# Scratch buffer for the output stage of the third (relation-typed) layer

A Trainium2 kernel in raw Bass, reviewed for correctness before it was run.

## The reference

~~~python
import numpy as np
import jax
import jax.numpy as jnp
def _softmax(x, axis=-1):
    return jax.nn.softmax(x, axis=axis)
def _gelu(x):
    return jax.nn.gelu(x, approximate=True)
def _silu(x):
    return jax.nn.silu(x)
def _sigmoid(x):
    return jax.nn.sigmoid(x)
def _layernorm(x, axis=-1, eps=1e-05):
    m = jnp.mean(x, axis=axis, keepdims=True)
    v = jnp.var(x, axis=axis, keepdims=True)
    return (x - m) / jnp.sqrt(v + eps)
def _scatter_add(tgt, idx, src, axis=0):
    return tgt.at[idx].add(src)
def _segment_sum(src, seg, n):
    return jax.ops.segment_sum(src, seg, n)
kernel_name = 'mk_gnn_preln_d2_gnn_r8_b230d1'
def setup_inputs(seed: int=0):
    np.random.seed(seed)
    _w = jnp.asarray
    def _rec_inputs():
        import jax
        import jax.numpy as jnp
        _gk = jax.random.key(seed)
        x = 7.22e-05 + 1 * jax.random.normal(jax.random.fold_in(_gk, 1), (6250, 256), jnp.float32)
        src = jax.random.randint(jax.random.fold_in(_gk, 2), (100000,), 0, 6250, jnp.int32)
        dst = jax.random.randint(jax.random.fold_in(_gk, 3), (100000,), 0, 6250, jnp.int32)
        _o = jnp.argsort(dst, stable=True)
        src = src[_o]
        dst = dst[_o]
        edge_type_64 = jax.random.randint(jax.random.fold_in(_gk, 12), (100000,), 0, 64, jnp.int32)
        return (x, src, dst, edge_type_64)
    x, src, dst, edge_type_64 = _rec_inputs()
    def _L0_gnn_setup():
        import jax, jax.numpy as jnp
        import numpy as np
        import math
        N = 4096
        E = N * 16
        D = 256
        H = 8
        DH = 32
        TD = H * DH
        FFN = 1024
        L = 2
        EPS = 1e-05
        def _layernorm(x, g, b):
            mu = jnp.mean(x, axis=-1, keepdims=True)
            var = jnp.mean(jnp.square(x - mu), axis=-1, keepdims=True)
            return (x - mu) * jax.lax.rsqrt(var + EPS) * g + b
        key = jax.random.key(seed)
        ks = jax.random.split(key, 16)
        w = lambda k, *s: jax.random.normal(k, s, dtype=jnp.float32) * 0.02
        return {'x': jax.random.normal(ks[0], (N, D), dtype=jnp.float32), 'edge_index': jax.random.randint(ks[1], (2, E), 0, N, dtype=jnp.int64).astype(jnp.int32), 'w_in': w(ks[2], D, D), 'b_in': jnp.zeros((D,), jnp.float32), 'ln1_g': jnp.ones((L, D), jnp.float32), 'ln1_b': jnp.zeros((L, D), jnp.float32), 'ln2_g': jnp.ones((L, D), jnp.float32), 'ln2_b': jnp.zeros((L, D), jnp.float32), 'wq': w(ks[3], L, D, TD), 'bq': jnp.zeros((L, TD), jnp.float32), 'wk': w(ks[4], L, D, TD), 'bk': jnp.zeros((L, TD), jnp.float32), 'wv': w(ks[5], L, D, TD), 'bv': jnp.zeros((L, TD), jnp.float32), 'wo': w(ks[6], L, TD, D), 'bo': jnp.zeros((L, D), jnp.float32), 'w1': w(ks[7], L, D, FFN), 'b1': jnp.zeros((L, FFN), jnp.float32), 'w2': w(ks[8], L, FFN, D), 'b2': jnp.zeros((L, D), jnp.float32)}
    _L0_gnn_all = _L0_gnn_setup()
    _L0_gnn_in = {k: v for k, v in _L0_gnn_all.items() if k in ('w_in', 'b_in', 'ln1_g', 'ln1_b', 'ln2_g', 'ln2_b', 'wq', 'bq', 'wk', 'bk', 'wv', 'bv', 'wo', 'bo', 'w1', 'b1', 'w2', 'b2')}
    del _L0_gnn_all
    def _L1_gnn_setup():
        import jax, jax.numpy as jnp
        import numpy as np
        N_NODES = 6250
        N_EDGES = 62500
        IN_DIM = 256
        HID = 64
        HEADS = 4
        N_REL = 64
        key = jax.random.key(seed)
        ks = jax.random.split(key, 16)
        s = 0.02
        return {'node_features': jax.random.normal(ks[0], (N_NODES, IN_DIM), jnp.float32), 'edge_index': jax.random.randint(ks[1], (2, N_EDGES), 0, N_NODES, jnp.int32), 'edge_relations': jax.random.randint(ks[2], (N_EDGES,), 0, N_REL, jnp.int32), 'query_emb': jax.random.normal(ks[3], (IN_DIM,), jnp.float32), 'Wq': jax.random.normal(ks[4], (IN_DIM, HID * HEADS), jnp.float32) * s, 'bq': jnp.zeros((HID * HEADS,), jnp.float32), 'Wk': jax.random.normal(ks[5], (IN_DIM, HID * HEADS), jnp.float32) * s, 'bk': jnp.zeros((HID * HEADS,), jnp.float32), 'Wv': jax.random.normal(ks[6], (IN_DIM, HID * HEADS), jnp.float32) * s, 'bv': jnp.zeros((HID * HEADS,), jnp.float32), 'rel_w': jax.random.normal(ks[7], (N_REL, HID), jnp.float32) * s, 'Wo': jax.random.normal(ks[8], (HID * HEADS, IN_DIM), jnp.float32) * s, 'bo': jnp.zeros((IN_DIM,), jnp.float32), 'gamma': jnp.ones((IN_DIM,), jnp.float32), 'beta': jnp.zeros((IN_DIM,), jnp.float32)}
    _L1_gnn_all = _L1_gnn_setup()
    _L1_gnn_in = {k: v for k, v in _L1_gnn_all.items() if k in ('query_emb', 'Wq', 'bq', 'Wk', 'bk', 'Wv', 'bv', 'rel_w', 'Wo', 'bo', 'gamma', 'beta')}
    del _L1_gnn_all
    return {'x': x, 'src': src, 'dst': dst, 'edge_type_64': edge_type_64, 'L0_gnn_w_in': _L0_gnn_in['w_in'], 'L0_gnn_b_in': _L0_gnn_in['b_in'], 'L0_gnn_ln1_g': _L0_gnn_in['ln1_g'], 'L0_gnn_ln1_b': _L0_gnn_in['ln1_b'], 'L0_gnn_ln2_g': _L0_gnn_in['ln2_g'], 'L0_gnn_ln2_b': _L0_gnn_in['ln2_b'], 'L0_gnn_wq': _L0_gnn_in['wq'], 'L0_gnn_bq': _L0_gnn_in['bq'], 'L0_gnn_wk': _L0_gnn_in['wk'], 'L0_gnn_bk': _L0_gnn_in['bk'], 'L0_gnn_wv': _L0_gnn_in['wv'], 'L0_gnn_bv': _L0_gnn_in['bv'], 'L0_gnn_wo': _L0_gnn_in['wo'], 'L0_gnn_bo': _L0_gnn_in['bo'], 'L0_gnn_w1': _L0_gnn_in['w1'], 'L0_gnn_b1': _L0_gnn_in['b1'], 'L0_gnn_w2': _L0_gnn_in['w2'], 'L0_gnn_b2': _L0_gnn_in['b2'], 'L1_gnn_query_emb': _L1_gnn_in['query_emb'], 'L1_gnn_Wq': _L1_gnn_in['Wq'], 'L1_gnn_bq': _L1_gnn_in['bq'], 'L1_gnn_Wk': _L1_gnn_in['Wk'], 'L1_gnn_bk': _L1_gnn_in['bk'], 'L1_gnn_Wv': _L1_gnn_in['Wv'], 'L1_gnn_bv': _L1_gnn_in['bv'], 'L1_gnn_rel_w': _L1_gnn_in['rel_w'], 'L1_gnn_Wo': _L1_gnn_in['Wo'], 'L1_gnn_bo': _L1_gnn_in['bo'], 'L1_gnn_gamma': _L1_gnn_in['gamma'], 'L1_gnn_beta': _L1_gnn_in['beta']}
def reference(x, src, dst, edge_type_64, L0_gnn_w_in, L0_gnn_b_in, L0_gnn_ln1_g, L0_gnn_ln1_b, L0_gnn_ln2_g, L0_gnn_ln2_b, L0_gnn_wq, L0_gnn_bq, L0_gnn_wk, L0_gnn_bk, L0_gnn_wv, L0_gnn_bv, L0_gnn_wo, L0_gnn_bo, L0_gnn_w1, L0_gnn_b1, L0_gnn_w2, L0_gnn_b2, L1_gnn_query_emb, L1_gnn_Wq, L1_gnn_bq, L1_gnn_Wk, L1_gnn_bk, L1_gnn_Wv, L1_gnn_bv, L1_gnn_rel_w, L1_gnn_Wo, L1_gnn_bo, L1_gnn_gamma, L1_gnn_beta):
    import jax
    import jax.numpy as jnp
    def _L0_gnn_ref(x, edge_index, w_in, b_in, ln1_g, ln1_b, ln2_g, ln2_b, wq, bq, wk, bk, wv, bv, wo, bo, w1, b1, w2, b2):
        import jax, jax.numpy as jnp
        import numpy as np
        import math
        N = 4096
        E = N * 16
        D = 256
        H = 8
        DH = 32
        TD = H * DH
        FFN = 1024
        L = 2
        EPS = 1e-05
        def _layernorm(x, g, b):
            mu = jnp.mean(x, axis=-1, keepdims=True)
            var = jnp.mean(jnp.square(x - mu), axis=-1, keepdims=True)
            return (x - mu) * jax.lax.rsqrt(var + EPS) * g + b
        n = x.shape[0]
        src0, dst0 = (edge_index[0], edge_index[1])
        deg = jax.ops.segment_sum(jnp.ones_like(src0, jnp.float32), dst0, num_segments=n)
        ar = jnp.arange(n, dtype=src0.dtype)
        src = jnp.concatenate([src0, ar])
        dst = jnp.concatenate([dst0, ar])
        h = x @ w_in + b_in
        scale = 1.0 / math.sqrt(DH)
        for l in range(L):
            xn = _layernorm(h, ln1_g[l], ln1_b[l])
            q = (xn @ wq[l] + bq[l]).reshape(n, H, DH)
            k = (xn @ wk[l] + bk[l]).reshape(n, H, DH)
            v = (xn @ wv[l] + bv[l]).reshape(n, H, DH)
            scores = jnp.einsum('ehd,ehd->eh', q[dst], k[src]) * scale
            m = jax.ops.segment_max(scores, dst, num_segments=n)
            ex = jnp.exp(scores - m[dst])
            z = jax.ops.segment_sum(ex, dst, num_segments=n)
            attn = ex / z[dst]
            agg = jax.ops.segment_sum(attn[:, :, None] * v[src], dst, num_segments=n)
            agg = jnp.where((deg > 0)[:, None, None], agg, 0.0)
            h = h + agg.reshape(n, TD) @ wo[l] + bo[l] * jnp.where(deg > 0, 1.0, 1.0)[:, None] * 0 + agg.reshape(n, TD) @ wo[l] * 0
            h = h - agg.reshape(n, TD) @ wo[l]
            h = h + (agg.reshape(n, TD) @ wo[l] + bo[l]) - bo[l] * 0
            xn2 = _layernorm(h, ln2_g[l], ln2_b[l])
            ffn = jax.nn.gelu(xn2 @ w1[l] + b1[l], approximate=False) @ w2[l] + b2[l]
            h = h + ffn
        return h
    def _L1_gnn_ref(node_features, edge_index, edge_relations, query_emb, Wq, bq, Wk, bk, Wv, bv, rel_w, Wo, bo, gamma, beta):
        import jax, jax.numpy as jnp
        import numpy as np
        N_NODES = 6250
        N_EDGES = 62500
        IN_DIM = 256
        HID = 64
        HEADS = 4
        N_REL = 64
        N = node_features.shape[0]
        D = rel_w.shape[1]
        H = Wq.shape[1] // D
        enh = node_features + 0.1 * query_emb[None, :]
        Q = (enh @ Wq + bq).reshape(N, H, D)
        K = (enh @ Wk + bk).reshape(N, H, D)
        V = (enh @ Wv + bv).reshape(N, H, D)
        src, dst = (edge_index[0], edge_index[1])
        rel = rel_w[edge_relations]
        mod_k = K[src] + 0.2 * rel[:, None, :]
        scores = jnp.einsum('ehd,ehd->eh', Q[dst], mod_k) / D ** 0.5
        seg_max = jax.ops.segment_max(scores, dst, num_segments=N)
        ex = jnp.exp(scores - seg_max[dst])
        denom = jax.ops.segment_sum(ex, dst, num_segments=N)
        w = ex / denom[dst]
        agg = jax.ops.segment_sum(w[:, :, None] * V[src], dst, num_segments=N)
        deg = jax.ops.segment_sum(jnp.ones((src.shape[0],), jnp.float32), dst, num_segments=N)
        msgs = jnp.where(deg[:, None, None] > 0, agg, V)
        out = msgs.reshape(N, H * D) @ Wo + bo
        x = out + node_features
        mu = jnp.mean(x, axis=-1, keepdims=True)
        var = jnp.var(x, axis=-1, keepdims=True)
        return (x - mu) / jnp.sqrt(var + 1e-05) * gamma + beta
    edge_index = jnp.stack([src, dst])
    h = jnp.maximum(_layernorm(x, axis=-1), 0.0)
    x = x + _L0_gnn_ref(h, edge_index, L0_gnn_w_in, L0_gnn_b_in, L0_gnn_ln1_g, L0_gnn_ln1_b, L0_gnn_ln2_g, L0_gnn_ln2_b, L0_gnn_wq, L0_gnn_bq, L0_gnn_wk, L0_gnn_bk, L0_gnn_wv, L0_gnn_bv, L0_gnn_wo, L0_gnn_bo, L0_gnn_w1, L0_gnn_b1, L0_gnn_w2, L0_gnn_b2)
    h = jnp.maximum(_layernorm(x, axis=-1), 0.0)
    x = x + _L1_gnn_ref(h, edge_index, edge_type_64, L1_gnn_query_emb, L1_gnn_Wq, L1_gnn_bq, L1_gnn_Wk, L1_gnn_bk, L1_gnn_Wv, L1_gnn_bv, L1_gnn_rel_w, L1_gnn_Wo, L1_gnn_bo, L1_gnn_gamma, L1_gnn_beta)
    return x
_drawn_inputs = setup_inputs
def setup_inputs(seed=0):
    import zlib
    import numpy as np
    out = dict(_drawn_inputs(seed))
    spreads = {'L0_gnn_b_in': (0.0, 0.1),
     'L0_gnn_ln1_g': (1.0, 0.6),
     'L0_gnn_ln1_b': (0.0, 0.484),
     'L0_gnn_ln2_g': (1.0, 0.2),
     'L0_gnn_ln2_b': (0.0, 0.424),
     'L0_gnn_bq': (0.0, 0.8),
     'L0_gnn_bk': (0.0, 2.0),
     'L0_gnn_bv': (0.0, 0.1),
     'L0_gnn_bo': (0.0, 0.1),
     'L0_gnn_b1': (0.0, 0.1),
     'L0_gnn_b2': (0.0, 0.1),
     'L1_gnn_bq': (0.0, 2.0),
     'L1_gnn_bk': (0.0, 2.0),
     'L1_gnn_bv': (0.0, 0.295),
     'L1_gnn_bo': (0.0, 0.1),
     'L1_gnn_gamma': (1.0, 0.2),
     'L1_gnn_beta': (0.0, 0.1)}
    factors = {'L0_gnn_wq': 8.0,
     'L0_gnn_wk': 8.0,
     'L1_gnn_query_emb': 7.698,
     'L1_gnn_Wq': 8.0,
     'L1_gnn_Wk': 8.0,
     'L1_gnn_rel_w': 200.0}
    for name, (base, spread) in spreads.items():
        noise = np.random.default_rng([zlib.crc32(name.encode()), seed]).standard_normal(out[name].shape)
        drawn = base * np.exp(spread * noise) if base else spread * noise
        out[name] = jnp.asarray(drawn.astype(out[name].dtype))
    for name, factor in factors.items():
        out[name] = (out[name] * factor).astype(out[name].dtype)
    return out
~~~

## The kernel before

This version failed with a data race:

~~~text
RaceCondition: Single-core race (core 0)
WRITE(h1) without proper synchronization with prior op READ(h1) which is DVE instruction #7180, but this WRITE is only synchronized with DVE instructions through #7179.
Prior Instruction I-12471 : DVE TensorTensor wait:S[outx]>=48 out=[dt.float32@rec_out_set+1280:[[2560, 128], [1, 256]]] in=[dt.float32@xna_set:[[256, 128], [1, 256]], dt.float32@h1_set:[[256, 128], [1, 256]]] op=AluOpType.add  update:S[recq]++1
Current Instruction I-12473 : DVE TensorTensor wait:S[w]>=49 out=[dt.float32@h1_set:[[256, 128], [1, 256]]] in=[dt.float32@rec_in_set+768:[[5120, 128], [1, 256]], dt.float32@ps_w_set:[[512, 128], [1, 256]]] op=AluOpType.add  update:S[residual]++1
~~~

Parts that the change does not touch are left out, as marked.

~~~python
from contextlib import ExitStack, nullcontext
import numpy as np
import concourse.bass as bass
from concourse import mybir
F32 = mybir.dt.float32
I32 = mybir.dt.int32
BF16 = mybir.dt.bfloat16
ALU = mybir.AluOpType
ACT = mybir.ActivationFunctionType
AX_X = mybir.AxisListType.X
P = 128
N = 6250
E = 100000
D = 256
F = 1024
NB = -(-N // P)
NPAD = NB * P
KD = D // P
KF = F // P
EP = -(-E // P)
EPAD = EP * P
CH = 4
CPS = 6
W = CH * CPS
KMAX = NB + E // W
HB = 17
NHB = EP // HB // 2
TYPES = 64
CLASSES = 64
SKIP = 8191
BIG = 3e38
EPS = 1e-5
REC = 5 * D
assert EP == HB * NHB * 2 and NB == 49
HEADS = [8, 8, 4]
RING = 4
SETTLED = []
DEPTH = 3
SCATTER_LAG = 4
# ... lines 40 to 64 left out
def build(nc, x, src, dst, edge_type_64, w, out):
    with ExitStack() as ctx:
        def sb(name, shape, dt=F32):
            return ctx.enter_context(nc.sbuf_tensor(name, shape, dt))
        def pb(name, shape, dt=F32):
            return ctx.enter_context(nc.psum_tensor(name, shape, dt))
        def sem(name):
            return ctx.enter_context(nc.semaphore(name))
        def dram(name, shape, dt=F32):
            return nc.dram_tensor(name, shape, dt).ap()
# ... lines 75 to 119 left out
        gamma = sb("gamma", [P, D])
        beta = sb("beta", [P, D])
        rel = sb("rel", [P, 2 * TYPES])
        rel_rest = sb("rel_rest", [P, 2 * TYPES])
# ... lines 124 to 144 left out
        aggT = sb("aggT", [P, KD, P])
        h1 = sb("h1", [P, D])
        xna = sb("xna", [P, D])
        xnaT = sb("xnaT", [P, KD, P])
        xnb = sb("xnb", [P, D])
        xnbT = sb("xnbT", [P, KD, P])
        bns = sb("bns", [P, 2, 6])
# ... lines 152 to 170 left out
        EW = EP + W
# ... lines 172 to 195 left out
        GR = 7
        GC = CLASSES * NB // GR
# ... lines 198 to 223 left out
        loads = [
# ... lines 225 to 229 left out
            (gamma[:], w["L1_gnn_gamma"].rearrange("(a n) -> a n", a=1).broadcast_to([P, D])),
            (beta[:], w["L1_gnn_beta"].rearrange("(a n) -> a n", a=1).broadcast_to([P, D])),
            (rel[0:TYPES, 0:TYPES], w["L1_gnn_rel_w"]),
            (rel[TYPES:2 * TYPES, TYPES:2 * TYPES], w["L1_gnn_rel_w"]),
# ... lines 234 to 253 left out
        with nc.Block() as block:
            @block.sync
            def _(sp):
# ... lines 257 to 260 left out
                sp.wait_ge(t_step, 1)
                for to, of in loads:
                    sp.dma_start(to, of, allow_slow_non_contiguous=True).then_inc(t_w, 16)
                with sp.Fori(0, NHB) as i:
                    for u in range(2):
# ... lines 266 to 332 left out
            def _(dve):
# ... lines 334 to 351 left out
                nc.vector.tensor_scalar(cls_iota, iota_f[:, 0:CLASSES], -float(CLASSES - 1), None,
                                        ALU.add).then_inc(t_oh, 1)
                dve.wait_ge(t_ld, 16)
                nc.vector.tensor_scalar(lo_i, dst_i, P - 1, None, ALU.bitwise_and)
# ... lines 356 to 375 left out
                step(nc.vector.tensor_copy(total, ps_big[:, 1, 0:NB]))
                step(nc.vector.tensor_tensor_scan(total_in, total, running[:, 0:NB], 0.0, ALU.add, ALU.add))
                step(nc.vector.tensor_tensor(first, total_in, total, ALU.subtract))
                step(nc.vector.tensor_tensor(first, first, ps_big[:, 0, 0:NB], ALU.add))
                step(nc.vector.tensor_scalar(cls, deg, float(CLASSES - 1), -1.0, ALU.min, ALU.mult))
                member_v = member.rearrange("p (c b) -> p c b", b=NB)
# ... lines 382 to 390 left out
                step(nc.vector.tensor_tensor(before, before, count, ALU.subtract))
                step(nc.vector.tensor_tensor_scan(running, count, running, 0.0, ALU.add, ALU.add))
                step(nc.vector.tensor_tensor(before, before, running, ALU.add))
                step(nc.vector.tensor_tensor(before, before, member, ALU.mult))
                step(nc.vector.tensor_reduce(rank_f, before.rearrange("p (c b) -> p b c", b=NB), AX_X, ALU.add))
                nc.vector.tensor_copy(payload[:, :, 1], first)
                nc.vector.tensor_copy(payload[:, :, 2], deg)
# ... lines 398 to 405 left out
                step(nc.vector.tensor_reduce(b0[:, 0:1], ps_t[0:NB, 0, :], AX_X, ALU.max))
                def ceil_div(to, of, by):
                    step(nc.vector.tensor_scalar(b0[:, 1:2], of, (by - 1) / 2, 1.0 / by, ALU.add, ALU.mult))
                    step(nc.vector.tensor_scalar(b0[:, 1:2], b0[:, 1:2], 8388608.0, None, ALU.add))
                    step(nc.vector.tensor_scalar(b0[:, 1:2], b0[:, 1:2], 8388608.0, None, ALU.subtract))
                    step(nc.vector.tensor_scalar(to, b0[:, 1:2], 1.0, None, ALU.max))
                ceil_div(b0[:, 2:3], b0[:, 0:1], CH)
                ceil_div(b0[:, 3:4], b0[:, 2:3], CPS)
                step(nc.vector.tensor_scalar(b0[:, 4:5], b0[:, 3:4], -1.0, -float(CPS), ALU.add, ALU.mult))
                step(nc.vector.tensor_tensor(b0[:, 4:5], b0[:, 4:5], b0[:, 2:3], ALU.add))
                nc.vector.nop().then_inc(t_cn, 1)
                dve.wait_ge(t_cs, 1)
# ... lines 418 to 447 left out
        def scales(step, n, done):
            step(nc.vector.reciprocal(rs[:, n, 0:1], sd[:, n:n + 1]))
            nc.vector.tensor_scalar(rs[:, n, 1:2], mv[:, n, 0:1], rs[:, n, 0:1], -1.0, ALU.mult,
                                    ALU.mult).then_inc(done, 1)
        def transposes(to, of, done):
            for c in range(KD):
                mm = nc.tensor.transpose(to[:, c, :], of[:, c * P:(c + 1) * P], ident[:])
            mm.then_inc(done, 1)
        def project(to, ofT, wt, row, cols=(0, D)):
            a, z = cols
            nc.tensor.matmul(to, ones_row[:], row[:, a:z], start=True, stop=False)
            for c in range(KD):
                mm = nc.tensor.matmul(to, ofT[:, c, :], wt[:, c, a:z], start=False, stop=(c == KD - 1))
            return mm
        def project_qkv(l, ofT, done):
# ... lines 463 to 482 left out
        with nc.Block() as block:
# ... lines 484 to 531 left out
            def _(dve):
                def part_a(b):
# ... lines 534 to 553 left out
                    def slots():
                        with dve.Fori(0, earlier + 1) as j:
# ... lines 556 to 566 left out
                            chain(nc.vector.scalar_tensor_tensor(out=index_f[:], in0=window[:, 0:W],
                                                                 scalar=-float(SKIP), in1=valid[:], op0=ALU.add,
                                                                 op1=ALU.mult))
                            chain(nc.vector.tensor_scalar(flat(idx[:, one(k % 2), :]), index_f[:], float(SKIP), None,
                                                          ALU.add))
                            nc.vector.tensor_scalar(round_at[:, 0:1], round_at[:, 0:1], float(W), None, ALU.add)
                            nc.vector.tensor_scalar(round_at[:, 1:2], round_at[:, 1:2], -float(W), None,
                                                    ALU.add).then_inc(p_slot, 1)
                            dve.wait_ge(p_slot, k + 1)
                            settle(dve)
# ... lines 577 to 608 left out
            def _(act):
                def part_a(b):
                    def normed():
                        par = b % 2
                        xr = flat(rec_in[:, one(par), 0:D])
                        act.wait_ge(p_rsa, b + 1)
                        nc.scalar.activation(xna[:], xr, ACT.Relu, scale=rs[:, 0, 0:1],
                                             bias=rs[:, 0, 1:2]).then_inc(p_xna, 1)
                        if not isinstance(b, int):
# ... lines 618 to 627 left out
                def part_b(b):
                    act.wait_ge(p_varb, b + 1)
                    deviation(1, p_sdb)
                    def normed():
                        act.wait_ge(p_rsb, b + 1)
                        nc.scalar.activation(xnb[:], flat(rec_out[:, one(b % 2), 3 * D:4 * D]), ACT.Identity,
                                             scale=rs[:, 1, 0:1], bias=rs[:, 1, 1:2]).then_inc(p_xnb, 1)
                    def turned():
# ... lines 636 to 670 left out
            def _(pe):
                def part_a(b):
                    pe.wait_ge(p_xna, b + 1)
                    transposes(ps_t, xna, p_ta)
                    def entry():
                        pe.wait_ge(p_taT, b + 1)
                        project(ps_w[:, 0:D], xnaT, w_in, b_in).then_inc(p_h, 1)
                    return entry
                def part_b(b):
                    pe.wait_ge(p_xnb, b + 1)
                    transposes(ps_t2, xnb, p_tb)
                    def qkv():
                        pe.wait_ge(p_tbT, b + 1)
# ... lines 684 to 697 left out
        between = {name: sem(name) for name in (
            "mul", "score", "relk", "to_exp", "exped", "scaled", "weighted", "summed", "acc", "agg", "round", "start",
            "norm", "residual", "second", "scale1", "scale2", "aggT", "aggTs", "w", "var1", "sd1", "var2", "sd2", "rs1", "xn1", "xT1", "xTs1", "f1", "g", "f2", "rs2", "xn2", "xT2", "xTs2", "qkv", "recq", "oh", "ohT", "ohTs", "relp", "outx", "mixed", "last",
            "arrived")}
        numbers = sorted(handle.num for handle in between.values())
        assert numbers[-1] - numbers[0] == len(numbers) - 1
        for l in range(3):
            H = HEADS[l]
            DH = D // H
# ... lines 707 to 737 left out
            with nc.Block() as block:
                @block.sync
                def _(sp):
                    if l == 1:
                        sp.dma_start(w_1[:], w["L0_gnn_w1"][1].rearrange("(c p) n -> p c n", p=P)).then_inc(s["wload"], 16)
                        sp.dma_start(w_2[:], w["L0_gnn_w2"][1].rearrange("(c p) n -> p c n", p=P)).then_inc(s["wload"], 16)
                    arrived, scored, done = (Passed(sp, s[name]) for name in ("arrived", "scaled", "recq"))
                    with sp.Fori(0, NB) as b:
                        _, _, earlier, rounds_before = block_counts(sp, b)
# ... lines 747 to 773 left out
                def _(pool):
                    summed, recorded = Passed(pool, s["summed"]), Passed(pool, s["recq"])
                    scattered = Passed(pool, s["scat"], 16)
                    def scatter(par):
                        def do(u):
                            if typed:
                                to, of = out, rec_out[:, u, 0:D]
                            else:
                                to, of = kv_dram[l + 1], rec_out[:, u, D:3 * D]
                            pool.indirect_dma_start(
                                to, bass.IndirectOffsetOnAxis(ap=scatter_to[:, u:u + 1], axis=0), of, None,
                                bounds_check=N - 1, oob_is_err=False).then_inc(s["scat"], 16)
                        recorded.wait()
# ... lines 787 to 821 left out
                def _(dve):
# ... lines 823 to 825 left out
                        settle(dve)
                        with dve.Fori(0, filled) as c:
                            at = types_slice(types, c)
                            nc.vector.tensor_tensor(
                                onehot[:, one(c), :].rearrange("p a (s n) -> p (a s) n", n=TYPES),
                                iota_f[:, 0:TYPES].unsqueeze(1).broadcast_to([P, CH, TYPES]),
                                at.unsqueeze(2).broadcast_to([P, CH, TYPES]), ALU.is_equal).then_inc(s["oh"], 1)
                        dve.nop()
                    def types_slice(types, c):
                        return types[:, bass.ds(c * CH, CH)]
                    def chunk_of(k, c, z):
                        return chunks[:, one((k % 2) * CPS + c), :, z * D:(z + 1) * D].rearrange("p a s d -> p (a s) d")
                    def scores(b, k, chunk0, filled, meanwhile=lambda: None):
                        q = flat(rec_in[:, one(b % RING), 0:D]).unsqueeze(1).broadcast_to([P, CH, D])
                        def wait(u):
                            dve.reg_add(sent[u], sent[u], filled * (16 * CH))
                            dve.wait_ge(kv_sem[u], dve.snap(sent[u], min_val=1))
                            settle(dve)
                        pick(dve, k % 2, wait)
                        nc.vector.memset(prod[:, 0:1], 0.0).then_inc(s["arrived"], 1)
                        if not typed:
                            dve.wait_ge(s["meta"], 16 * (k + 1))
                        def add_relation(c):
                            dve.wait_ge(s["relp"], chunk0 + c + 1)
                            at = chunk_of(k, c, 0).rearrange("p s (h d) -> p s h d", h=H)
                            nc.vector.tensor_tensor(
                                at, at, rel_of(chunk0 + c).unsqueeze(2).broadcast_to([P, CH, H, DH]),
                                ALU.add).then_inc(s["relk"], 1)
                        def products(c):
                            if typed:
                                dve.wait_ge(s["relk"], chunk0 + c + 1)
                            at = chunk_of(k, c, 0)
                            nc.vector.tensor_tensor(at, at, q, ALU.mult).then_inc(s["mul"], 1)
                        def head_sums(c):
                            dve.wait_ge(s["mul"], chunk0 + c + 1)
                            nc.vector.tensor_reduce(
                                scw[:, slice(c * CH * H, (c + 1) * CH * H) if isinstance(c, int) else
                                    bass.ds(c * (CH * H), CH * H)].rearrange("p (s h) -> p s h", h=H),
                                chunk_of(k, c, 0).rearrange("p s (h d) -> p s h d", h=H), AX_X,
                                ALU.add).then_inc(s["score"], 1)
                        if typed:
                            add_relation(0)
                        else:
                            products(0)
                        meanwhile()
                        settle(dve)
                        with dve.If(filled > 1) if not isinstance(filled, int) else nullcontext():
                            with dve.Fori(1, filled) as c:
                                if typed:
                                    products(c - 1)
                                    add_relation(c)
                                else:
                                    products(c)
                                head_sums(c - 1)
                            dve.nop()
                        if typed:
                            products(filled - 1)
                        head_sums(filled - 1)
                    def rel_of(chunk):
                        return ps_rel[:, one(chunk % 2), :].rearrange("p a (s d) -> p (a s) d", d=TYPES)
                    def maxima(step, k, chunk0, filled):
                        dve.wait_ge(s["score"], chunk0 + filled)
                        cap = flat(meta[:, one(k % 2), 0:W]).unsqueeze(2).broadcast_to([P, W, H])
                        nc.vector.tensor_copy(smw[:, W * H:], mrun[:, 0:H])
                        step(nc.vector.tensor_tensor(smw[:, 0:W * H].rearrange("p (s h) -> p s h", h=H),
                                                     scw.rearrange("p (s h) -> p s h", h=H), cap, ALU.min))
                        step(nc.vector.tensor_reduce(mrun[:, 0:H], smw.rearrange("p (s h) -> p h s", h=H), AX_X,
                                                     ALU.max))
                        view = smw.rearrange("p (s h) -> p s h", h=H)
                        nc.vector.tensor_tensor(view, view, mrun[:, 0:H].unsqueeze(1).broadcast_to([P, W + 1, H]),
                                                ALU.subtract).then_inc(s["to_exp"], 1)
                    def rescale(step, b, k):
                        dve.wait_ge(s["exped"], k + 1)
                        dve.wait_ge(s["acc"], k + b + 1)
                        alpha = exw[:, W * H:]
                        step(nc.vector.tensor_tensor(
                            acc_scaled[:].rearrange("p (h d) -> p h d", h=H), acc[:].rearrange("p (h d) -> p h d", h=H),
                            alpha.unsqueeze(2).broadcast_to([P, H, DH]), ALU.mult))
                        step(nc.vector.tensor_tensor(alpha, alpha, zrun[:, 0:H], ALU.mult))
                        nc.vector.tensor_reduce(zrun[:, 0:H], exw.rearrange("p (s h) -> p h s", h=H), AX_X,
                                                ALU.add).then_inc(s["scaled"], 1)
                    def weigh(k, chunk0, filled):
                        with dve.Fori(0, filled) as c:
                            at = chunk_of(k, c, 1).rearrange("p s (h d) -> p s h d", h=H)
                            wt = exw[:, bass.ds(c * (CH * H), CH * H)].rearrange("p (s h) -> p s h", h=H)
                            nc.vector.tensor_tensor(at, at, wt.unsqueeze(3).broadcast_to([P, CH, H, DH]),
                                                    ALU.mult).then_inc(s["weighted"], 1)
                        dve.nop()
                    def start(b):
                        dve.wait_ge(s["rec"], 16 * (b + 1))
                        r = rec_in[:, one(b % RING), :]
                        step = Steps(dve, s["start"], b * (1 if typed else 2))
                        if typed:
                            nc.vector.memset(mrun[:], -1e37)
                            step(nc.vector.memset(zrun[:], 0.0))
                        else:
                            nc.vector.memset(zrun[:], 1.0)
                            step(nc.vector.tensor_tensor(prod[:], flat(r[:, :, 0:D]), flat(r[:, :, D:2 * D]), ALU.mult))
                            step(nc.vector.tensor_reduce(mrun[:, 0:H], prod[:].rearrange("p (h d) -> p h d", h=H),
                                                         AX_X, ALU.add))
                    def weight_sums(b, k):
                        step = Steps(dve, s["norm"], b * 2)
                        dve.wait_ge(s["scaled"], k + 1)
                        if typed:
                            step(nc.vector.tensor_scalar(rz[:, 0:H], zrun[:, 0:H], 1e-30, None, ALU.max))
                            step(nc.vector.reciprocal(rz[:, 0:H], rz[:, 0:H]))
                        else:
                            step(nc.vector.reciprocal(rz[:, 0:H], zrun[:, 0:H]))
                            step(nc.vector.tensor_scalar(rz[:, 0:H], rz[:, 0:H], has_edge[:, one(b)], None, ALU.mult))
                    def finish(b, rounds):
                        dve.wait_ge(s["acc"], rounds + b + 1)
                        ins = nc.vector.tensor_tensor(
                            agg[:].rearrange("p (h d) -> p h d", h=H), acc[:].rearrange("p (h d) -> p h d", h=H),
                            rz[:, 0:H].unsqueeze(2).broadcast_to([P, H, DH]), ALU.mult)
                        if typed:
                            ins.then_inc(s["mixed"], 1)
                            dve.wait_ge(s["mixed"], b + 1)
                            ins = nc.vector.scalar_tensor_tensor(
                                out=agg[:], in0=flat(rec_in[:, one(b % RING), 2 * D:3 * D]), scalar=no_edge[:, one(b)],
                                in1=agg[:], op0=ALU.mult, op1=ALU.add)
                        ins.then_inc(s["agg"], 1)
                    def residual(b):
                        step = Steps(dve, s["residual"], b * 2)
                        dve.wait_ge(s["w"], b + 1)
                        step(nc.vector.tensor_tensor(h1[:], flat(rec_in[:, one(b % RING), 3 * D:4 * D]), ps_w[:, 0:D],
                                                     ALU.add))
                        stats(step, 0, h1[:], s["var1"])
                    def second(b):
                        step = Steps(dve, s["second"], b * (1 if typed else 2))
                        x_in = flat(rec_in[:, one(b % RING), 4 * D:5 * D])
                        to = rec_out[:, one(b % 2), :]
                        if not isinstance(b, int) or b >= 2:
                            scattered.wait()
                            if not typed:
                                stored.wait()
                            settle(dve)
                        nc.vector.tensor_copy(scatter_to[:, one(b % 2)], flat(node_rank[:, one(b), 0:1]))
                        if typed:
                            dve.wait_ge(s["xn1"], b + 1)
                            step(nc.vector.tensor_tensor(xna[:], xna[:], gamma[:], ALU.mult))
                            nc.vector.tensor_tensor(h1[:], beta[:], x_in, ALU.add).then_inc(s["outx"], 1)
                            dve.wait_ge(s["outx"], b + 1)
                            nc.vector.tensor_tensor(flat(to[:, :, 0:D]), xna[:], h1[:], ALU.add).then_inc(s["recq"], 1)
                            return
                        dve.wait_ge(s["f2"], b + 1)
                        if l == 0:
                            h = flat(to[:, :, 3 * D:4 * D])
                            step(nc.vector.tensor_tensor(h, h1[:], ps_w[:, D:2 * D], ALU.add))
                            stats(step, 1, h, s["var2"])
                        else:
                            step(nc.vector.tensor_tensor(h1[:], h1[:], ps_w[:, D:2 * D], ALU.add))
                            x1 = flat(to[:, :, 4 * D:5 * D])
                            nc.vector.tensor_tensor(x1, h1[:], x_in, ALU.add).then_inc(s["outx"], 1)
                            dve.wait_ge(s["outx"], b + 1)
                            stats(step, 1, x1, s["var2"])
                    def scales1(b):
                        dve.wait_ge(s["sd1"], b + 1)
                        scales(Steps(dve, s["scale1"], b), 0, s["rs1"])
                    def scales2(b):
                        dve.wait_ge(s["sd2"], b + 1)
                        scales(Steps(dve, s["scale2"], b), 1, s["rs2"])
                    def iteration(b):
                        def second_part():
                            if exists(b - 2):
                                second(b - 2)
                        if exists(b):
                            counts = block_counts(dve, b)
                            k, chunk0, filled = last_round(counts)
                            start(b)
                            def finish_last():
                                if exists(b - 1):
                                    finish(b - 1, counts[3])
                            def whole(k, chunk0, filled):
                                extra = Steps(dve, s["round"], dve.snap(extras, min_val=0))
                                if typed:
                                    rel_onehots(k, chunk0, filled)
                                scores(b, k, chunk0, filled)
                                maxima(extra, k, chunk0, filled)
                                rescale(extra, b, k)
                                weigh(k, chunk0, filled)
                                dve.reg_add(extras, extras, 4)
                            finish_last()
                            settle(dve)
                            earlier_rounds(dve, counts, whole)
                            last = Steps(dve, s["last"], b * 4)
                            if typed:
                                rel_onehots(k, chunk0, filled)
                            scores(b, k, chunk0, filled)
                            second_part()
                            maxima(last, k, chunk0, filled)
                        else:
                            if exists(b - 1):
                                finish(b - 1, last_round(block_counts(dve, b - 1))[0] + 1)
                            second_part()
                        if exists(b - 1):
                            residual(b - 1)
                        if exists(b):
                            rescale(last, b, k)
                        if exists(b - 2) and not typed:
                            scales2(b - 2)
                        if exists(b - 1):
                            scales1(b - 1)
                        if exists(b):
                            weigh(k, chunk0, filled)
                            weight_sums(b, k)
                    sent = [dve.alloc_register(f"l{l}_sent{u}") for u in range(2)]
                    extras = dve.alloc_register(f"l{l}_extras")
                    for reg in (*sent, extras):
                        dve.reg_mov(reg, 0)
                    scattered, stored = Passed(dve, s["scat"], 16), Passed(dve, s["recst"], 16)
                    iterate(dve, iteration)
                @block.scalar
                def _(act):
                    def sum_out(k):
                        act.wait_ge(s["summed"], k + 1)
                        nc.scalar.copy(acc[:], ps_acc[:, 0:D]).then_inc(s["acc"], 1)
                    def turn_sums(b):
                        act.wait_ge(s["aggT"], b + 1)
                        nc.scalar.copy(aggT[:], ps_t).then_inc(s["aggTs"], 1)
                    def exp_round(k):
                        act.wait_ge(s["to_exp"], k + 1)
                        nc.scalar.activation(exw, smw, ACT.Exp, scale=scale).then_inc(s["exped"], 1)
                    def onehots(chunk0, filled):
                        with act.Fori(0, filled) as c:
                            act.wait_ge(s["ohT"], chunk0 + c + 1)
                            nc.scalar.copy(onehotT, ps_oh).then_inc(s["ohTs"], 1)
                        act.nop()
                    def start(b):
                        act.wait_ge(s["rec"], 16 * (b + 1))
                        if not isinstance(b, int) or b:
                            act.wait_ge(s["agg"], b)
                            settle(act)
                        if typed:
                            nc.scalar.copy(acc[:], zeros_b[:]).then_inc(s["acc"], 1)
                        else:
                            nc.scalar.copy(acc[:], flat(rec_in[:, one(b % RING), 2 * D:3 * D])).then_inc(s["acc"], 1)
                    def feed_forward(b):
                        act.wait_ge(s["xT1"], b + 1)
                        for c in range(KD):
                            ins = nc.scalar.activation(xnaT[:, c, :], ps_t[:, c, :], ACT.Identity,
                                                       scale=ln2[:, l, 0, c:c + 1], bias=ln2[:, l, 1, c:c + 1])
                        ins.then_inc(s["xTs1"], 1)
                        for f in range(KF):
                            act.wait_ge(s["f1"], b * 2 + f // 4 + 1)
                            nc.scalar.activation(gT[:, f, :], ps_big[:, f // 4, (f % 4) * P:(f % 4 + 1) * P], ACT.Gelu,
                                                 bias=b_1[:, l, f:f + 1]).then_inc(s["g"], 1)
                    def normed1(b):
                        act.wait_ge(s["rs1"], b + 1)
                        nc.scalar.activation(xna[:], h1[:], ACT.Identity, scale=rs[:, 0, 0:1],
                                             bias=rs[:, 0, 1:2]).then_inc(s["xn1"], 1)
                    def normed2(b):
                        to = rec_out[:, one(b % 2), :]
                        act.wait_ge(s["rs2"], b + 1)
                        if l == 0:
                            nc.scalar.activation(xnb[:], flat(to[:, :, 3 * D:4 * D]), ACT.Identity,
                                                 scale=rs[:, 1, 0:1], bias=rs[:, 1, 1:2]).then_inc(s["xn2"], 1)
                            nc.scalar.copy(flat(to[:, :, 4 * D:5 * D]), flat(rec_in[:, one(b % RING), 4 * D:5 * D]))
                        else:
                            nc.scalar.activation(xnb[:], flat(to[:, :, 4 * D:5 * D]), ACT.Relu,
                                                 scale=rs[:, 1, 0:1], bias=rs[:, 1, 1:2]).then_inc(s["xn2"], 1)
                            act.wait_ge(s["xn2"], b + 1)
                            nc.scalar.copy(flat(to[:, :, 3 * D:4 * D]), xnb[:])
                    def record(b):
                        to = rec_out[:, one(b % 2), :]
                        act.wait_ge(s["xT2"], b + 1)
                        for c in range(KD):
                            if l == 0:
                                ins = nc.scalar.activation(xnbT[:, c, :], ps_t2[:, c, :], ACT.Identity,
                                                           scale=ln1[:, 1, 0, c:c + 1], bias=ln1[:, 1, 1, c:c + 1])
                            else:
                                ins = nc.scalar.activation(xnbT[:, c, :], ps_t2[:, c, :], ACT.Identity,
                                                           bias=query[:, c:c + 1])
                        ins.then_inc(s["xTs2"], 1)
                        act.wait_ge(s["qkv"], b + 1)
                        nc.scalar.copy(flat(to[:, :, 0:2 * D]), ps_big[:, 0, :])
                        nc.scalar.copy(flat(to[:, :, 2 * D:3 * D]), ps_big[:, 1, 0:D]).then_inc(s["recq"], 1)
                        act.wait_ge(s["recq"], b + 1)
                        if not isinstance(b, int) or b:
                            act.wait_ge(s["recst"], 16 * b)
                            settle(act)
                        act.dma_start(rec_dram[l + 1][one(b)].rearrange("a p n -> p (a n)"),
                                      flat(to)).then_inc(s["recst"], 16)
                    def iteration(b):
                        if exists(b - 2) and not typed:
# ... lines 1110 to 1145 left out
                def _(pe):
# ... lines 1147 to 1183 left out
                    def feed_forward(b):
                        pe.wait_ge(s["xn1"], b + 1)
                        transposes(ps_t, xna, s["xT1"])
                        pe.wait_ge(s["xTs1"], b + 1)
                        if l == 1:
                            pe.wait_ge(s["wload"], 32)
                            settle(pe)
                        if not isinstance(b, int) or b >= 2:
                            pe.wait_ge(s["recq"], b - 1)
                            settle(pe)
                        for f in range(KF):
                            to = ps_big[:, f // 4, (f % 4) * P:(f % 4 + 1) * P]
                            for c in range(KD):
                                mm = nc.tensor.matmul(to, w_1[:, c, f * P:(f + 1) * P], xnaT[:, c, :],
                                                      start=(c == 0), stop=(c == KD - 1))
                            if f % 4 == 3:
                                mm.then_inc(s["f1"], 1)
                    def feed_out(b):
                        to = ps_w[:, D:2 * D]
                        nc.tensor.matmul(to, ones_row[:], b_2[:, l, :], start=True, stop=False)
                        for f in range(KF):
                            pe.wait_ge(s["g"], b * KF + f + 1)
                            mm = nc.tensor.matmul(to, gT[:, f, :], w_2[:, f, :], start=False, stop=(f == KF - 1))
                        mm.then_inc(s["f2"], 1)
                    def next_qkv(b):
                        pe.wait_ge(s["xn2"], b + 1)
                        transposes(ps_t2, xnb, s["xT2"])
                        pe.wait_ge(s["xTs2"], b + 1)
                        project_qkv(l + 1, xnbT, s["qkv"])
# ... lines 1213 to 1236 left out
_WEIGHTS = [
# ... lines 1238 to 1242 left out
def kernel(**inputs):
# ... lines 1244 to 1247 left out
    def give(name, a):
        arrays[f"in_{name}"] = a
        aps[name] = nc.dram_tensor(f"in_{name}", a.shape, mybir.dt.from_np(a.dtype), kind="ExternalInput").ap()
# ... lines 1251 to 1260 left out
    out = nc.dram_tensor("out", (N, D), F32, kind="ExternalOutput").ap()
# ... lines 1262 to 1265 left out
~~~

## The change

In the typed layer, `second` forms the final output of a node block as normalised value times gamma, plus beta, plus the residual input. The partial sum `beta + x_in` needs a scratch tile, and the change keeps it in `xnb` instead of `h1`. The typed layer makes no second normalised tensor, so `xnb` is idle there. `h1` is then left to `residual` and `normed1` alone, which the tail of the software pipeline runs back to back with `second`.

~~~diff
--- before.py
+++ after.py
@@ -962,11 +962,11 @@
                         nc.vector.tensor_copy(scatter_to[:, one(b % 2)], flat(node_rank[:, one(b), 0:1]))
                         if typed:
                             dve.wait_ge(s["xn1"], b + 1)
                             step(nc.vector.tensor_tensor(xna[:], xna[:], gamma[:], ALU.mult))
-                            nc.vector.tensor_tensor(h1[:], beta[:], x_in, ALU.add).then_inc(s["outx"], 1)
+                            nc.vector.tensor_tensor(xnb[:], beta[:], x_in, ALU.add).then_inc(s["outx"], 1)
                             dve.wait_ge(s["outx"], b + 1)
-                            nc.vector.tensor_tensor(flat(to[:, :, 0:D]), xna[:], h1[:], ALU.add).then_inc(s["recq"], 1)
+                            nc.vector.tensor_tensor(flat(to[:, :, 0:D]), xna[:], xnb[:], ALU.add).then_inc(s["recq"], 1)
                             return
                         dve.wait_ge(s["f2"], b + 1)
                         if l == 0:
                             h = flat(to[:, :, 3 * D:4 * D])
~~~

## The check

The check is the build for the chip, then a run in the instruction-level simulator with its race detector on. The run must end, and the outputs must be finite and agree with the reference within bounds. The ways it can end:

A. it passes
B. a data race: two accesses to the same memory (SBUF, PSUM or DRAM) that nothing orders, a PSUM bank conflict among them
C. a semaphore race: a wait that different increments can meet, or an increment or clear that is not ordered with a wait and can change what the wait sees
D. deadlock or hang: instructions wait on each other for ever, whether the build finds the cycle, the simulator stops, or the run times out
E. NaN or inf turns up in an output or on the way
F. wrong values: finite, but they differ from the reference by more than the check allows
G. a read of memory that was never written or still holds another tile's data, or an access out of bounds
H. the build refuses the kernel: no space, an operand or instruction that the hardware rules do not allow, or a check of the builder such as low-precision accumulation
I. the chip stops the program with an error

## The review, before the run

**The reported pair.** The waits `S[outx]>=48` and `S[w]>=49` place it in trip 49 of layer 2. There `exists(49)` is false, so `second(47)` is followed directly by `residual(48)`. In trips up to 48, `maxima(last, ...)` sits between them and its steps order the two. In the tail nothing did: the last add read `h1`, and the next instruction overwrote it while waiting only on `w`. The Trainium skill's "VectorE: DVE Perf Modes" says the pipeline drain does not replace a semaphore for dependent instructions on one engine, so the complaint fits.

**`h1` after the change.** Its writer is `residual`. Its readers are `stats` on DVE and `normed1` on ACT. Before `residual(48)` writes, `second(47)` has passed `dve.wait_ge(s["xn1"], b + 1)`, that is xn1 >= 48, so ACT's read for block 47 is done. The `stats` read of block 47 lies a whole trip back, with later DVE steps waited on since. Safe.

**`xnb` within the typed layer.**
- Write to read inside one call: the write increments `outx`, and `dve.wait_ge(s["outx"], b + 1)` precedes the add. There is one increment per block, so the values are 1 to 49. Safe.
- Read in `second(b-3)` to write in `second(b-2)`: in the loop, `maxima`, `residual`, `rescale` and `scales1` lie between, with waits on DVE's own later increments.
- Tail, `second(47)` to `second(48)`: `residual(48)` and `scales1(48)` lie between. `scales1` waits on `sd1`, which follows DVE's `var1`, and `second(48)` waits xn1 >= 49, which follows `rs1`. All of these come after the old read. Safe.
- Other users within the layers: `normed2` on ACT and `next_qkv` on PE are the visible ones. The first visible call group in ACT's iteration is guarded by `not typed`, and layer 2 has no next projection.
- Layer 1's last PE and ACT reads of `xnb` are in an earlier `nc.Block()`. The layers hand over `rec_dram` and `kv_dram` and reuse buffers across that same boundary, and the run had already crossed it twice.

**`xna`.** The gamma product comes before the add, and the `outx` wait covers it because it is on a later DVE instruction. ACT's next write, `normed1(48)`, waits rs1 >= 49, issued by `scales1(48)` after the add. Safe.

**`rec_out` and `scatter_to`.** `second(48)` reuses slot 0, last used by block 46. `scattered.wait()` is called once per block from b = 1, so it asks for 48·16 here. `recq` still rises once per block, on the add, after the `scatter_to` copy. Unchanged.

**`rs`, `mv`, `bns`, `sd` in the tail.** The xn1 >= 48 wait covers ACT's read of `rs` for block 47. The steps of `weight_sums` in trip 48 follow `scales1(47)`, so the new `stats` writes are ordered. Layers 0 and 1 ran the same order for these.

**What had not run yet.** Only the rest of trip 49, trip 50, the last two scatters and the block's end. Layers 0 and 1 have already run tails of the same shape.

**Shapes and space.** `xnb`, `beta` and `x_in` are all [128, 256] fp32. No allocation is added, and all tensor operands start at partition 0.

**Numerics.** The value is still `xna*gamma + (beta + x_in)`, in the same order. `x_in` is columns 4D:5D, which layer 1 filled with `x1`, so the outer residual is right. The bounds check `N - 1` drops the 22 padding rows.

**Least trust.** The left-out lines come first: `onehotT` and `ps_oh` are used like views, and if such a view lay on `xnb`, the new write would collide with it. `xnbT`, which has a one-hot block's [P, 2, P] shape, would be the more natural host. Next is the final comparison, which the earlier run never reached.

A 83%, B 6%, C 1%, D 2%, E 1%, F 6%, G 0.5%, H 0.3%, I 0.2%.
Forecast: A.

## The result

The version passed the check.

## Why

**The race that was removed.** The tool text pairs a read of `h1` behind `S[outx]>=48` with a write of `h1` behind `S[w]>=49`. From the code, `outx` is waited at `b + 1` in `second` and `w` at `b + 1` in `residual`, so the pair is `second(47)` and `residual(48)`. Both run in trip 49. There `exists(49)` is false, so the `else` branch calls `finish(48)`, then `second_part()`, and `residual(b - 1)` follows.

In trips 2 to 48 `maxima(last, k, chunk0, filled)` stands between the two. Its steps make DVE wait on increments of its own that come after the add. In trip 49 that call is skipped, and the only wait left was `w`, which PE raises. The earlier try agrees: its report names block 47, and no earlier block of the same code was reported.

**`h1` now.** `residual(48)` writes it after `second(47)` has passed `dve.wait_ge(s["xn1"], b + 1)` at 48, so ACT has finished `normed1(47)`. The `stats` read for block 47 was covered in trip 48, where `scales1(47)` waited on `sd1`. `second` no longer touches `h1` in the typed layer.

**`xnb` inside one call.** `nc.vector.tensor_tensor(xnb[:], beta[:], x_in, ALU.add).then_inc(s["outx"], 1)` is followed by `dve.wait_ge(s["outx"], b + 1)` and then by the add. With one increment per block, the values run from 1 to 49. Without that wait the add would read `xnb` while nothing orders it behind the write.

**`xnb` from block to block.** The next write after the read in `second(47)` is in `second(48)`, in trip 50. Between them, in trip 49, DVE issues `residual(48)` and then `scales1(48)`, which waits `sd1` at 49. That value needs `var1` from a DVE instruction issued after the add. `second(48)` then waits `xn1` at 49 as well. The same read-to-write distance that was too short for `h1` is therefore a full trip for `xnb`.

**`xnb` and other engines.** Within the layers, the visible users elsewhere are `normed2` on ACT and `next_qkv` on PE, which belong to the work that forms the next layer's record. `part_b` on ACT and PE also uses `xnb`, in an `nc.Block()` that comes before the layers. The new write stands under `if typed:`. The same replacement in layers 0 and 1 would have put a DVE write on a tile that ACT fills and PE transposes (not run).

**The choice of tile.** `agg` would have been a bad scratch. In trip 49 `finish(48)` fills it before `second_part()` runs, so `second(47)` would have overwritten block 48's sums, and no quoted wait shows that the transpose had read them by then (not run).

**Values.** The sum is still `xna*gamma + (beta + x_in)` in the same order, all operands fp32 and [128, 256]. The passing run decides that the outputs agree within the bounds.

**What is not settled.** No run shows whether the old order ever gave wrong numbers, since the earlier try stopped at the report. The bodies of `Steps`, `Passed`, `iterate` and `stats`, and the views behind `onehotT` and `ps_oh`, are left out. That none of them collides with `xnb` rests on the passing run. The numeric margin is not shown.

## On a chip

The pass covers the simulator only; no run on a chip is shown. The Trainium skill's "VectorE: DVE Perf Modes" reports stale same-engine read-after-write on trn2 when no semaphore stands between, and here the `outx` wait stands between the write of `xnb` and its read. What the removed write-after-read on `h1` would have done on a chip is not shown.

## The review in hindsight

The review was right, and the deciding step was to turn the two semaphore values into blocks and a trip. It found that trip 49 is the first in which `maxima` no longer separates `second` from `residual`. It then asked of `xnb` the same question that `h1` had failed: what lies between `second(47)` and `second(48)` in the tail. The answer, `residual(48)` and `scales1(48)` with `sd1` and `xn1` at 49, closes it by quoted waits.

One step is looser than it looks. The review supports the reported pair with the rule that the pipeline drain is no substitute for a semaphore, and says the complaint "fits". That page measures read-after-write, while the pair on `h1` is a read followed by a write. The detector's report itself is the evidence there, and the forecast does not depend on the rule.

Its 6% for a data race, with a hidden view over `xnb` as the first doubt it names, was a fair reserve for lines left out above. The run found no collision.

## What to carry to other kernels

In a software-pipelined loop, list for each reused buffer what orders its last read before its next write, and do it again for the drain trips, where whole calls drop out. An order that comes only from waits inside a call that happens to lie between vanishes in a trip that skips the call, as it did for `h1` in trip 49. When a scratch tile is moved, check the new tile for its own next writer in those trips, and for users on other engines in every variant of the code that shares it.
